# A change to a kernel

A Trainium2 kernel in raw Bass for eight cores. Each change is traced through the code before it is run; then its result is given, and at the end why.

## The inputs

From the reference program:

~~~python
kernel_name = 'mk_macaron_d1_jaxref_1024_c2f859'
def setup_inputs(seed: int = 0):
    np.random.seed(seed)
    _w = jnp.asarray
    def _L0_attn_setup():
        import jax, jax.numpy as jnp
        import numpy as np
        D_MODEL = 1024
        key = jax.random.key(seed)
        kx, kq, kk, kv = jax.random.split(key, 4)
        B, T, D = (4, 2048, D_MODEL)
        bound = np.sqrt(6.0 / D) / np.sqrt(3.0)
        x = jax.random.normal(kx, (B, T, D), dtype=jnp.float32)
        w_q = jax.random.uniform(kq, (D, D), jnp.float32, -bound, bound)
        w_k = jax.random.uniform(kk, (D, D), jnp.float32, -bound, bound)
        w_v = jax.random.uniform(kv, (D, D), jnp.float32, -bound, bound)
        return {'x': x, 'w_q': w_q, 'w_k': w_k, 'w_v': w_v}
    _L0_attn_in = _L0_attn_setup()
    def _L0_ffn_setup():
        import jax, jax.numpy as jnp
        import numpy as np
        EPS = 1e-05
        def _quantize(W):
            gamma = jnp.mean(jnp.abs(W))
            return jnp.clip(jnp.round(W / (gamma + EPS)), -1.0, 1.0)
        key = jax.random.key(seed)
        k_x, k_w1, k_b1, k_w2, k_b2 = jax.random.split(key, 5)
        n_embd = 1024
        d_ff = 4 * n_embd
        B, S = (4, 4096)
        bound1 = 1.0 / np.sqrt(n_embd)
        bound2 = 1.0 / np.sqrt(d_ff)
        x = jax.random.normal(k_x, (B, S, n_embd), dtype=jnp.float32)
        W1 = jax.random.uniform(k_w1, (d_ff, n_embd), jnp.float32, -bound1, bound1)
        b1 = jax.random.uniform(k_b1, (d_ff,), jnp.float32, -bound1, bound1)
        W2 = jax.random.uniform(k_w2, (n_embd, d_ff), jnp.float32, -bound2, bound2)
        b2 = jax.random.uniform(k_b2, (n_embd,), jnp.float32, -bound2, bound2)
        return {'x': x, 'W1': W1, 'b1': b1, 'W2': W2, 'b2': b2}
    _L0_ffn_in = _L0_ffn_setup()
    _d = {
        "L0_attn_x": _L0_attn_in["x"],
        "L0_attn_w_q": _L0_attn_in["w_q"],
        "L0_attn_w_k": _L0_attn_in["w_k"],
        "L0_attn_w_v": _L0_attn_in["w_v"],
        "L0_ffn_W1": _L0_ffn_in["W1"],
        "L0_ffn_b1": _L0_ffn_in["b1"],
        "L0_ffn_W2": _L0_ffn_in["W2"],
        "L0_ffn_b2": _L0_ffn_in["b2"],
    }
    _x0 = _d["L0_attn_x"]
    _d["L0_attn_x"] = jax.random.normal(jax.random.fold_in(jax.random.key(seed), 1), (16, 2048, 1024), dtype=_x0.dtype)
    del _x0
    return _d
~~~

## The kernel

This version passes the check below. Parts that the changes do not touch are left out, as marked.

~~~python
import numpy as np
import ml_dtypes
from contextlib import ExitStack
import concourse.bass as bass
import concourse.mybir as mybir
from concourse.bass_utils import run_bass_kernel_spmd
F32 = mybir.dt.float32
BF16 = mybir.dt.bfloat16
F16 = mybir.dt.float16
FP8 = mybir.dt.float8e4
ALU = mybir.AluOpType
ACTF = mybir.ActivationFunctionType
AX = mybir.AxisListType.X
D = 1024
DC = D // 128
T = 2048
NSEQ = 2
F = 4096
FC = F // 128
FS = F // 512
UT = 4
UPS = T // (UT * 128)
NU = NSEQ * UPS
EPS_LN = 1e-5
EPS_Q = 1e-5
N_CORES = 8
ORDER = [("FA", 0), ("AT", 0)]
for _c in range(NU - 1):
    ORDER += [("FA", _c + 1), ("FB", _c), ("AT", _c + 1)]
ORDER += [("FB", NU - 1)]
QUERIES = "Q0 Q1 Q2 Q3 Q4 Q5 Q6 A0 Q7 A1 V0 B0 "
ENTRY, ENTRIES = {}, []
for _kind, _c in ORDER:
    if (_kind, _c) not in (("FA", 0), ("AT", 0)):
        ENTRY[_kind, _c] = len(ENTRIES)
        ENTRIES += [("V", 0), ("V", 1)] if _kind == "AT" else [("P", _n) for _n in range(7)]
STEPS = (
    QUERIES + "S0 S1 S2 S3 A2 V1 B1 V2 A3 V3 B2 V4 V5 T0 B3 V6 T1 V7 O0 R0 T2 O1 T3 O2 X0 O3",
    QUERIES + "S0 S1 A2 V1 B1 V2 S2 A3 V3 B2 S3 V4 V5 B3 V6 T0 V7 T1 O0 R0 T2 O1 T3 O2 X0 O3",
    QUERIES + "S0 A2 V1 B1 S1 V2 A3 V3 B2 S2 V4 V5 B3 S3 V6 T0 V7 T1 R0 O0 T2 O1 T3 O2 X0 O3",
    QUERIES + "S0 A2 V1 B1 V2 S1 V3 A3 V4 B2 S2 V5 V6 B3 S3 T0 V7 T1 R0 O0 T2 O1 T3 O2 X0 O3",
# ... lines 42 to 53 stand in the diff
        "S3": ("A", (0, 2)), "A22": ("A", (0, 2)), "S4": ("Y", (0, 1))}
BLOCK = {"A11": (0, 0), "S1": (1, 1), "A12": (0, 0), "S2": (0, 1), "S3": (1, 1), "A22": (1, 0), "S4": (0, 1)}
OPENS = ("A11", "S1", "A12")
A_USES, Y_USES = (4, 1, 4, 1), (2, 2)
SEQ = [("P1", 0), ("P2", 0), ("P2", 1), ("P6", 0), ("P5", 0), ("P7", 0)]
for _q in range(1, FS):
    SEQ += [("P1", _q)] + ([("P2", _q + 1)] if _q + 1 < FS else [])
    SEQ += [("P4", _q - 1), ("P6", _q), ("P3", _q - 1), ("P5", _q), ("P7", _q)]
SEQ += [("F", 0), ("P4", FS - 1), ("P3", FS - 1)]
PIECES = (("P1",), ("P2",), ("P6", "P5", "P7"), ("P3", "P4"))
PIECE_END = {"P1": 0, "P2": 1, "P7": 2, "P3": 3}
W1_AT = {"P1": 0, "P2": 1, "P6": 2, "P5": 3, "P7": 4, "P3": 5, "P4": 6}
BLOCKS = [({"P1": "C11", "P7": "C22", "P3": "C12"}[n], q) for n, q in SEQ if n in ("P1", "P7", "P3")]
H_HALF = 1 + max(k for k, (n, q) in enumerate(BLOCKS) if q < FS // 2)
LN_AT = {}
for _i in range(4):
    _k = BLOCKS.index(("C11", 2 * _i))
    LN_AT[_k] = ("first", _i)
    LN_AT[_k + 1 if _i else _k] = ("second", _i) if _i else ("both", _i)
    LN_AT[_k + 3] = ("norm", _i)
    LN_AT[_k + 4] = ("turn", _i)
PASSES = 2 * NU - 1
class Ring:
    def __init__(self, n):
        self.c = [0] * n
        self.p = 0
    def take(self):
# ... lines 81 to 90 left out
    def more(self, uses):
        for b, n in enumerate(uses):
            self.c[b] += n
    def used(self, b):
        return self.c[b]
def products(A, Y):
    at = {}
    for q in range(FS):
        for n in ("P1", "P6", "P7", "P4"):
            at[n, q] = (q % 2, A.again(q % 2))
        at["P2", q] = (2 + q % 2, A.again(2 + q % 2))
        for n in ("P5", "P3"):
            at[n, q] = (q % 2, Y.again(q % 2))
    return at
def build_program():
    nc = bass.Bass("TRN2", target_bir_lowering=False, dynamic_dma_scratch_size=2048)
    x = nc.dram_tensor("x", [NSEQ * T, D], F32, kind="ExternalInput").ap()
    w1t = nc.dram_tensor("w1t", [16, 128, 2048], F32, kind="ExternalInput").ap()
    w2t = nc.dram_tensor("w2t", [16, 128, 2048], F32, kind="ExternalInput").ap()
    wqT = nc.dram_tensor("wqT", [128, DC, D], F32, kind="ExternalInput").ap()
    wkT = nc.dram_tensor("wkT", [2, 128, DC, 512], F32, kind="ExternalInput").ap()
    wv = nc.dram_tensor("wv", [2, 128, DC, 512], F32, kind="ExternalInput").ap()
    b1r = nc.dram_tensor("b1r", [128, FC], F32, kind="ExternalInput").ap()
    b2r = nc.dram_tensor("b2r", [128, D], F32, kind="ExternalInput").ap()
    idm = nc.dram_tensor("id128", [128, 128], BF16, kind="ExternalInput").ap()
    onesf = nc.dram_tensor("onesf", [128, 128], F32, kind="ExternalInput").ap()
    mask = nc.dram_tensor("mask", [128, 128], BF16, kind="ExternalInput").ap()
    out = nc.dram_tensor("out", [NSEQ * T, D], F32, kind="ExternalOutput").ap()
    w1b = nc.dram_tensor("w1b", [FS, 128, 4096], FP8, kind="Internal").ap()
    w1q = nc.dram_tensor("w1q", [FS, 128, 4096], FP8, kind="Internal").ap()
# ... lines 121 to 128 stand in the diff
        return ctx.enter_context(nc.sbuf_tensor(name, shape, dt))
    big = SB("big", [128, 16 * 2048], F32)
    big_bf = big.bitcast(BF16)
    big_h = big.bitcast(F16)
    big_f8 = big.bitcast(FP8)
    def slot(s):
        return big[:, s * 2048:(s + 1) * 2048]
    def w_slot(mat, j):
        if mat == 0 and j % 4 == 0:
            return hb_f[:, j // 4 * 2048:(j // 4 + 1) * 2048]
        return slot(SLOT[j] if mat == 1 else W1_SLOT[j])
    def w_sem(mat, j):
        if mat == 0 and j % 4 == 0:
            return dF[17 + j // 4], 16
        if mat == 0:
            return dF[W1_SLOT[j]], 16
        return dF[SLOT[j]], 32 if j >= 4 else 16
    V0, K0, AV0, XB0, X1 = 0, 4 * 4096, 8 * 4096, 10 * 4096, 11 * 2048
    def V_(j, lo, hi):
        return big_bf[:, V0 + j * D + lo:V0 + j * D + hi]
    def K_(ci, lo, hi):
        return big_bf[:, K0 + ci * T + lo:K0 + ci * T + hi]
    def AV_(h, ci, lo, hi):
        o = AV0 + h * 4096 + ci * 512
        return big_bf[:, o + lo:o + hi]
    rg = SB("rg", [128, 20480], FP8)
    rg_h = rg.bitcast(F16)
    tsum = rg_h[:, 0:3072].rearrange("p (k e) -> p k e", k=3)
    def W1S_(s, fh):
        o = 8192 + s * 4096 + fh * 2048
        return rg[:, o:o + 2048]
    def W1_(s):
        return rg[:, 8192 + s * 4096:8192 + (s + 1) * 4096]
    def W1P_(parity):
        o = 6144 + (1 - parity) * 7168
        return rg[:, o:o + 7168]
    def W2Q_(s):
        return rg[:, 0:8192] if s == 0 else big_f8[:, (12 + s) * 8192:(13 + s) * 8192]
    def W2_(fc, k):
        o = k * 4096 + fc % 8 * 512
        return W2Q_(fc // 8)[:, o:o + 512]
    WQT = big_bf[:, V0:V0 + 8192].rearrange("p (c d) -> p c d", c=DC)
    WKT = [big_bf[:, V0 + 8192 + hf * 4096:V0 + 8192 + (hf + 1) * 4096].rearrange("p (c d) -> p c d", c=DC)
           for hf in range(2)]
    def W2S_(r, fc):
        o = (13 + r) * 8192 + fc * 512
        return big_f8[:, o:o + 512]
    def WV_(c, h, ci):
        if c == 0:
            o = V0 + (1 + h) * 4096
# ... lines 179 to 185 stand in the diff
    def X_(c, i):
        if c % 2 == 0:
            return x03[:, i * D:(i + 1) * D]
        return big[:, X1 + i * D:X1 + (i + 1) * D]
    hb = SB("hb", [128, FC * 512], BF16)
    hb_f = hb.bitcast(F32)
    hb_t = hb[:, :].rearrange("p (f t) -> p f t", f=FC)
    def A_(i, j, pair):
        t = 2 * pair + i
        return hb_t[:, j * 16:(j + 1) * 16, t * 128:(t + 1) * 128]
    s3 = SB("s3", [128, 2, 16, 128], BF16)
    tb = s3.bitcast(FP8).reshape([128, 2, 4096])
    part = s3.bitcast(F32).reshape([128, 4, 2, 256])
    id_h = part.bitcast(F16).reshape([128, 4096])[:, 0:128]
    P1_PART, P7_PART = part[:, 0], part[:, 1]
    def P6_PART(q):
        return part[:, 2 + q % 2]
    def h_(fc, lo, hi):
        return hb[:, fc * 512 + lo:fc * 512 + hi]
    def hq_(q, fh, th):
        o = (4 * q + 2 * fh) * 512
        return hb[:, o:o + 1024].rearrange("p (s t) -> p s t", s=2)[:, :, th * 256:(th + 1) * 256]
    def Q_(co, lo, hi):
        return hb[:, co * 512 + lo:co * 512 + hi]
    def P_(i, lo, hi):
        return hb[:, 4096 + i * 2048 + lo:4096 + i * 2048 + hi]
    def PT_(i, lo, hi):
# ... lines 213 to 223 left out
    def xt_(kind, th, d):
        v = XT[kind == "FB"].rearrange("p (b c i) -> p b c i", c=DC, i=32)
# ... lines 226 to 228 left out
    xm = SB("xm", [128, D], BF16)
    xm_h = xm.bitcast(F16)
    ym = SB("ym", [128, D], BF16)
    ym_h = ym.bitcast(F16)
    b2h = SB("b2h", [128, D], F32)
# ... lines 234 to 247 left out
    rs = SB("rs", [128, UT, 4], F32)
    rsum = SB("rsum", [128, UT], F32)
    ri = SB("ri", [128, UT], F32)
    def PS(name):
        return ctx.enter_context(nc.psum_tensor(name, [128, 512], F32))
    pA = [PS(f"pA{i}") for i in range(4)]
    pY = [PS(f"pY{i}") for i in range(2)]
    pT = [PS(f"pT{i}") for i in range(2)]
    pTb = [t.bitcast(BF16) for t in pT]
    pTh = [t.bitcast(F16) for t in pT]
    pAb = [t.bitcast(BF16) for t in pA]
    def SEM(name):
        return ctx.enter_context(nc.semaphore(name))
    fullA = [SEM(f"fullA{i}") for i in range(4)]
    freeA = [SEM(f"freeA{i}") for i in range(4)]
    fullY = [SEM(f"fullY{i}") for i in range(2)]
    freeY = [SEM(f"freeY{i}") for i in range(2)]
    fullT = [SEM(f"fullT{i}") for i in range(2)]
    freeT = [SEM(f"freeT{i}") for i in range(2)]
    dC = SEM("dC")
    dB2 = SEM("dB2")
    dX = [SEM(f"dX{i}") for i in range(8)]
    dO = [SEM(f"dO{i}") for i in range(8)]
    dF = [SEM(f"dF{i}") for i in range(21)]
    dW1 = [[SEM(f"dW1{i}_{g}") for g in range(4)] for i in range(2)]
    dTS = [SEM(f"dTS{i}") for i in range(4)]
# ... lines 274 to 293 stand in the diff
    dAV = [SEM(f"dAV{i}") for i in range(2)]
    s_abs = SEM("s_abs")
    v_abs = SEM("v_abs")
    v_thr = SEM("v_thr")
    v_rnd = SEM("v_rnd")
    s_q = SEM("s_q")
    v_bn = SEM("v_bn")
    v_st = SEM("v_st")
    s_ln = SEM("s_ln")
    s_rs = SEM("s_rs")
    v_xm = SEM("v_xm")
    g_b2 = SEM("g_b2")
    v_cm = SEM("v_cm")
    v_ng = SEM("v_ng")
    v_rs = SEM("v_rs")
    v_ri = SEM("v_ri")
    def place(c):
        return c % UPS
    def x_sem(c, i):
        return (c % 2) * 4 + i
    def ln_index():
        at, n = {}, 0
        at["LN1", 0] = n
        n += UT
        for kind, c in ORDER:
            if kind == "FA" and c == 0:
                at["LN2", 0] = n
                n += UT
            elif kind == "AT" and c + 1 < NU:
                at["LN1", c + 1] = n
                n += UT
            elif kind == "FA":
                at["LN3", c - 1] = n
                n += UT
            elif kind == "FB" and c + 1 < NU:
                at["LN2", c + 1] = n
                n += UT
            elif kind == "AT":
                at["LN3", c] = n
                n += UT
        return at
# ... lines 335 to 340 left out
    def pass_of(kind, c):
        return [k for k in ORDER if k[0] != "AT"].index((kind, c)) - 1
    def tile_of(which, c, i):
        return LN[which, c] - 2 * UT + i
    def wait_turned(e, which, c):
        u = LN[which, c] // 4
        e.wait_ge(dT[u % 2], 64 * (u // 2))
    def sync_prog(e):
        A, Y = Ring(4), Ring(2)
        def load_x(c, i):
            e.dma_start(out=X_(c, i), in_=x[(c * UT + i) * 128:(c * UT + i + 1) * 128, :]
                        ).then_inc(dX[x_sem(c, i)], 16)
        def ln_write(which, c, i):
            n = tile_of(which, c, i)
            src, dst = (ym, lnk) if which == "LN2" else (ym_h, lnx)
            e.wait_ge(v_tr, n + 1)
            e.dma_start(out=dst[n // 4, (n % 4) * 4:(n % 4 + 1) * 4].rearrange("a j q e -> (a j) (q e)"),
                        in_=src[:, :]).then_inc(dWr, 16)
        def ln_read(which, c):
            n = tile_of(which, c, 0)
            if which == "LN2":
                src = lnk[n // 4]
                dst = xa_bf
            else:
                src = lnx[n // 4]
                dst = XT[which == "LN3"]
            e.wait_ge(dWr, 16 * (n + UT))
            for q in range(4):
                e.dma_start(out=dst[32 * q:32 * q + 32, 0:4096].rearrange("j (a e) -> j a e", a=16),
# ... lines 370 to 376 stand in the diff
            for j in range(16):
                if j == 6:
                    for i in range(UT):
                        load_x(0, i)
                    e.dma_start(out=b2h[:], in_=b2r).then_inc(dB2, 16)
                e.dma_start(out=w_slot(0, j), in_=w1t[j]).then_inc(w_sem(0, j)[0], 16)
            for k in range(4):
                load_w2(k, SLOT[k])
            k = 4
            for j in range(16):
                e.wait_ge(s_q, j + 1)
# ... lines 388 to 428 stand in the diff
            what, k = ENTRIES[n]
            s = 13 + n % 3
            if what == "P":
                e.dma_start(out=big_f8[:, s * 8192:(s + 1) * 8192], in_=w2s[k]).then_inc(dW2[n % 3], 16)
            else:
                e.dma_start(out=big_bf[:, s * 4096:(s + 1) * 4096], in_=wv_d[k].rearrange("p c d -> p (c d)")
                            ).then_inc(dW2[n % 3], 16)
        def load_w1(n, g):
            fs, to, sem = n % FS, W1P_(n % 2), dW1[n % 2][g]
            if g < 2:
                e.dma_start(out=to[:, g * 1024:(g + 1) * 1024], in_=w1b[fs, :, g * 1024:(g + 1) * 1024]
                            ).then_inc(sem, 16)
            elif g == 2:
                e.dma_start(out=to[:, 2048:5120], in_=w1q[fs, :, 0:3072]).then_inc(sem, 16)
            else:
                e.dma_start(out=to[:, 5120:6144], in_=w1q[fs, :, 3072:4096]).then_inc(sem, 16)
                e.dma_start(out=to[:, 6144:7168], in_=w1b[fs, :, 3072:4096]).then_inc(sem, 16)
        def hooks(kind, c):
            if kind == "FA":
                return ("LN3", c - 1) if c > 0 else None
            return ("LN2", c + 1) if c + 1 < NU else None
        def first_loads():
            e.wait_ge(dB, 96)
# ... lines 452 to 458 stand in the diff
            if kind == "FA" and c == 0:
                A.skip(FC)
                return
            at = products(A, Y)
            norm = hooks(kind, c)
            for name, q in SEQ:
                n = pass_of(kind, c) * FS + q + 2
                if name in PIECE_END:
                    b, u = at[name, q]
                    e.wait_ge(fullY[b] if name == "P3" else fullA[b], u)
                    if n < PASSES * FS:
                        load_w1(n, PIECE_END[name])
                if norm and name == "P7" and q % 2 == 1:
                    ln_write(*norm, q // 2)
        def attention(c):
            which, cc = next_norm(c)
            for kind, n in steps(c):
                if kind == "Q":
                    A.take()
                elif kind == "V":
                    b, u = Y.take()
                    if n % 4 == 3 and c > 0:
                        e.wait_ge(fullY[b], u)
                        load_entry(ENTRY["AT", c] + n // 4 + 3)
# ... lines 483 to 489 stand in the diff
                        first_loads()
                elif kind == "S":
                    A.skip(place(c) + 1)
                elif kind == "O":
                    (A, Y)[n % 2].skip(2)
        def ffn2(kind, c):
            if kind == "FA" and c == 0:
                A.skip(4)
                Y.skip(2)
                return
            def store(i, free, b, u):
                e.wait_ge(free[b], u)
                e.dma_start(out=out[(c * UT + i) * 128:(c * UT + i + 1) * 128, :], in_=X_(c, i)
                            ).then_inc(dO[x_sem(c, i)], 16)
            for q, name in enumerate(PRODUCTS):
                ring, full, free = {"A": (A, fullA, freeA), "Y": (Y, fullY, freeY)}[BANK[name][0]]
                (b0, b1) = BANK[name][1]
                u0 = ring.again(b0)
                u1 = ring.again(b1)
                e.wait_ge(full[b1], u1)
                load_entry(ENTRY[kind, c] + q + 3)
                if q == 0 and hooks(kind, c):
                    ln_read(*hooks(kind, c))
                if kind == "FB" and name == "A22":
                    store(1, free, b0, u0)
                    store(3, free, b1, u1)
# ... lines 516 to 524 left out
        for kind, c in ORDER:
# ... lines 526 to 534 left out
    def tensor_prog(e):
        A, Y, R = Ring(4), Ring(2), Ring(2)
# ... lines 537 to 542 left out
        def flipped(which, i, ps, idm):
# ... lines 544 to 546 left out
            for ci in range(DC):
# ... lines 548 to 555 left out
        def last_rows(i):
# ... lines 557 to 561 left out
            for ci in range(DC):
# ... lines 563 to 585 left out
        def product_a():
            e.wait_ge(dQ, 16)
            state["a"] = []
            for n in range(16):
                kb, hf = n % DC, n // DC
                if kb == 0:
                    e.wait_ge(dK[hf], 16)
# ... lines 593 to 595 left out
                for dc in range(DC):
                    m = e.matmul(pA[b][:], WQT[:, dc, kb * 128:(kb + 1) * 128], WKT[hf][:, dc, :],
                                 start=(dc == 0), stop=(dc == DC - 1))
                m.then_inc(fullA[b], 1)
                state["a"].append((b, u))
        def ffn1_direct():
            for b, u in state["rows"]:
                e.wait_ge(freeT[b], u)
            x8 = xa.rearrange("p (b c i) -> p b c i", c=DC, i=32)
            for fc in range(FC):
                if fc % 2 == 0:
                    e.wait_ge(s_q, fc // 2 + 1)
                w = W1S_(fc // 4 % 3, fc // 2 % 2)
                b, u = open_bank(A, freeA)
                for ci in range(DC):
                    o = ci * 256 + fc % 2 * 128
                    m = e.matmul(wide(pA[b], 512), w[:, o:o + 128], x8[:, :, ci, :],
                                 start=(ci == 0), stop=(ci == DC - 1))
# ... lines 614 to 616 left out
        def product1(name, q, at, kind, c):
            b, u = at[name, q]
            n = pass_of(kind, c) * FS + q
# ... lines 620 to 637 left out
        def ffn1(kind, c):
# ... lines 639 to 641 left out
            at = products(A, Y)
            transposed("LN1" if kind == "FA" else "LN3", c)
            for name, q in SEQ:
                if name == "F":
                    for p in (FS // 2 - 2, FS // 2 - 1):
                        b, u = at["P4", p]
                        e.wait_ge(freeA[b], u)
                    e.wait_ge(v_h, 3 * FS * pass_of(kind, c) + H_HALF)
                    product2(kind, c, 0, 0)
                else:
                    product1(name, q, at, kind, c)
# ... lines 653 to 655 left out
        def ffn2(kind, c):
            if kind == "FA" and c == 0:
# ... lines 658 to 667 left out
                for fc, i in order:
                    if fc % 2 == 0 and i == 0:
                        e.wait_ge(s_q, 16 + fc // 2 + 1)
# ... lines 671 to 687 left out
        def product2(kind, c, q, pair):
            name = PRODUCTS[q]
            m0 = state["ff2"]
            sums = {"S1": (1, 2), "S3": (3, 4), "S2": (5, 6), "S4": (7, 8)}
# ... lines 692 to 700 left out
            if name == "S1":
                lhs = s3[:, pair]
            else:
                lhs = A_(*{"A11": (0, 0), "S3": (1, 0), "A12": (0, 1), "S2": (0, 0),
                           "A22": (1, 1), "S4": (0, 1)}[name], pair)
# ... lines 706 to 710 left out
        def attention(c):
# ... lines 712 to 715 left out
            def queries(co):
                if co % 4 == 0 and c == 0:
                    for b, u in state["a"][co // 4 * DC + 4:(co // 4 + 1) * DC]:
                        e.wait_ge(freeA[b], u)
                b, u = open_bank(A, freeA)
                for ci in range(DC):
                    m = e.matmul(pA[b][:], AV_(co // 4, ci, co % 4 * 128, (co % 4 + 1) * 128),
                                 K_(ci, col, col + 512), start=(ci == 0), stop=(ci == DC - 1))
                m.then_inc(fullA[b], 1)
                exp_at["Q", co] = (b, u)
            def scores(i):
                for ch in range(p + 1):
# ... lines 728 to 730 left out
                    for ci in range(DC):
# ... lines 732 to 734 left out
                        m = e.matmul(pA[b][:, 0:w], Q_(ci, i * 128, (i + 1) * 128),
                                     K_(ci, ch * 512, ch * 512 + w),
                                     start=(ci == 0), stop=(ci == DC - 1 and ch < p))
# ... lines 738 to 740 left out
            def values(n):
# ... lines 742 to 748 left out
                for ci in range(DC):
                    m = e.matmul(pY[b][:], K_(ci, col + i * 128, col + (i + 1) * 128),
                                 WV_(c, dh, ci), start=(ci == 0), stop=(ci == DC - 1))
# ... lines 752 to 787 left out
            for kind, n in steps(c):
# ... lines 789 to 794 left out
                elif kind == "T":
# ... lines 796 to 803 left out
        for kind, c in ORDER:
# ... lines 805 to 811 left out
    def vector_prog(e):
        A, Y, R = Ring(4), Ring(2), Ring(2)
# ... lines 814 to 838 left out
        def scaled(which, c, i):
# ... lines 840 to 853 left out
            e.tensor_scalar(flat[:, :], X_(c, i), mv[:, n % 4, 0:1], rstd[:, n % 4:n % 4 + 1],
                            ALU.subtract, ALU.mult).then_inc(v_xm, 1)
        def turn(which, c, i):
# ... lines 857 to 861 left out
            e.transpose(turned[:, :].rearrange("p (q b i) -> p q b i", q=4, b=DC),
                        flat[:, :].rearrange("p (b q j) -> p q b j", b=DC, q=4)).then_inc(v_tr, 1)
        def operand_sums(kind, c):
# ... lines 865 to 870 left out
            if n == 0:
                e.wait_ge(g_t, 4)
                e.wait_ge(dB, 96)
            e.tensor_tensor(ts_(0), xt_(kind, 1, 0), xt_(kind, 0, 0), ALU.subtract).then_inc(v_t, 1)
            e.wait_ge(v_t, n + 1)
            e.tensor_tensor(ts_(1), xt_(kind, 1, 1), ts_(0), ALU.subtract).then_inc(v_t, 1)
            e.tensor_tensor(xt_(kind, 1, 0), xt_(kind, 1, 1), xt_(kind, 1, 0), ALU.subtract).then_inc(v_t, 1)
            e.wait_ge(v_t, n + 2)
            e.tensor_tensor(ts_(2), xt_(kind, 0, 1), ts_(1), ALU.subtract).then_inc(v_t, 1)
        def key_tiles(c):
            wait_turned(e, "LN2", c)
            keys = big_bf[:, K0:K0 + DC * T].rearrange("p (c t) -> p c t", c=DC)
            for i in range(UT):
                o = place(c) * 512 + i * 128
                e.tensor_copy(keys[:, :, o:o + 128].rearrange("p c (b i) -> p b c i", i=32),
                              xa_bf[:, i * 1024:(i + 1) * 1024].rearrange("p (b c i) -> p b c i", c=DC, i=32)
                              ).then_inc(v_k, 1)
        def first_keys(i):
            b, u = A.take()
            keys = big_bf[:, K0:K0 + DC * T].rearrange("p (c t) -> p c t", c=DC)
            e.wait_ge(fullA[b], u)
            e.tensor_copy(keys[:, :, i * 128:(i + 1) * 128], pAb[b][:, :].rearrange("p (c t) -> p c t", c=DC)
                          ).then_inc(freeA[b], 1)
        def last_rows(i):
            b, u = R.take()
            e.wait_ge(fullT[b], u)
            e.tensor_copy(XT[1][:, i * 1024:(i + 1) * 1024].rearrange("p (b c i) -> p c b i", c=DC, i=32),
                          pTh[b][:, :].rearrange("p (c b i) -> p c b i", c=DC, i=32)).then_inc(freeT[b], 1)
            state["last"].append((b, u))
        def first_rows():
            e.wait_ge(dC, 64)
            e.tensor_copy(id_h, id_sb[:]).then_inc(v_id, 1)
            def rows(i):
                b, u = R.take()
                e.wait_ge(fullT[b], u)
                e.tensor_copy(xa[:, i * 1024:(i + 1) * 1024].rearrange("p (b c i) -> p c b i", c=DC, i=32),
                              pTh[b][:, :].rearrange("p (c b i) -> p c b i", c=DC, i=32)).then_inc(freeT[b], 1)
            for i in range(2):
                stats("LN1", 0, i)
            for i in range(2):
                scaled("LN1", 0, i)
            for i in range(2):
                rows(i)
                stats("LN1", 0, i + 2)
                scaled("LN1", 0, i + 2)
            for i in range(2, UT):
                rows(i)
        def scale(mat):
            b, u = Y.take()
            e.wait_ge(fullY[b], u)
            e.reduce_sum(gs[:, mat:mat + 1], pY[b][:, 0:16], axis=AX).then_inc(freeY[b], 1)
            e.wait_ge(freeY[b], u)
            e.tensor_scalar(gm[:, mat:mat + 1], gs[:, mat:mat + 1], 1.0 / (D * F), EPS_Q,
                            ALU.mult, ALU.add).then_inc(v_thr, 1)
            e.wait_ge(v_thr, 2 * mat + 1)
            e.reciprocal(inv[:, mat:mat + 1], gm[:, mat:mat + 1]).then_inc(v_thr, 1)
            e.wait_ge(v_thr, 2 * mat + 2)
        def rounded(mat, j):
            e.tensor_scalar(w_slot(mat, j), w_slot(mat, j), inv[:, mat:mat + 1], MAGIC,
                            ALU.mult, ALU.add).then_inc(v_rnd, 1)
        def w1_sums(k):
# ... lines 932 to 941 stand in the diff
            e.wait_ge(v_w1, 4 * k + 1)
            e.tensor_tensor(s2, s1, f0[:, 0:1024], ALU.subtract, saturate=False).then_inc(v_w1, 1)
            e.wait_ge(v_w1, 4 * k + 3)
            e.tensor_tensor(s4, f0[:, 1024:2048], s2, ALU.subtract, saturate=False).then_inc(v_w1, 1)
        def sum_abs(k):
            sem, count = w_sem(1, k)
            e.wait_ge(sem, count)
            e.reduce_sum(gp[:, 1, k:k + 1], w_slot(1, k), axis=AX, apply_absolute_value=True
                         ).then_inc(v_abs, 1)
        def ffn1(kind, c):
            if kind == "FA":
                which, cc = "LN3", c - 1
                hooks = c > 0
            else:
                which, cc = "LN2", c + 1
                hooks = c + 1 < NU
            if kind == "FA" and c == 0:
                for j in range(3):
                    rounded(0, j)
                for fc in range(FC):
                    if fc == FC - 2:
                        for k in DVE_SUMS:
                            if k >= 12:
                                sum_abs(k)
                        scale(1)
                        rounded(1, 0)
# ... lines 968 to 978 left out
            at = products(A, Y)
            done = 3 * FS * pass_of(kind, c)
            def block(name, q, extra, f_half, t_half, ready):
                nonlocal done
                b, u = at[name, q]
                free, full, ps = (freeY, fullY, pY) if name in ("P5", "P3") else (freeA, fullA, pA)
                e.wait_ge(full[b], u)
                xb, xu = at[ready, q]
# ... lines 987 to 993 left out
            for k, (name, q) in enumerate(BLOCKS):
# ... lines 995 to 998 left out
                else:
                    block("P3", q, P6_PART(q), 0, 1, "P6")
                if hooks and k in LN_AT:
                    what, i = LN_AT[k]
                    {"first": stats_first, "second": stats_second, "both": stats, "norm": scaled, "turn": turn
                     }[what](which, cc, i)
            e.wait_ge(v_h, done)
        def ffn2(kind, c):
            if kind == "FA" and c == 0:
                for j in range(2, 16):
                    rounded(1, j)
                    if j in (5, 9, 13):
                        w1_sums((j - 5) // 4)
                for i in range(UT):
                    ring, free, full, ps = ((A, freeA, fullA, pA), (A, freeA, fullA, pA),
                                            (Y, freeY, fullY, pY), (R, freeT, fullT, pT))[i]
                    e.wait_ge(g_b2, b2_index(kind, c, i))
                    marks = []
                    for dh in range(2):
                        b, u = ring.take()
                        e.wait_ge(full[b], u)
                        xt = X_(c, i)[:, dh * 512:(dh + 1) * 512]
                        e.scalar_tensor_tensor(xt, ps[b][:], 0.5, xt, ALU.mult, ALU.add).then_inc(free[b], 1)
                        marks.append((free, b, u))
                    state["y_of"][c, i] = marks
                    if i > 0:
                        first_keys(i - 1)
# ... lines 1026 to 1034 stand in the diff
            state["ff2"] += 1
            last = {}
            def add(name, pair):
                i, k = BLOCK[name]
                ring, free, full, ps = {"A": (A, freeA, fullA, pA), "Y": (Y, freeY, fullY, pY)}[BANK[name][0]]
                b = BANK[name][1][pair]
                u = ring.again(b)
                if (pair, i, k) in last:
                    f, fb, fu = last[pair, i, k]
                    e.wait_ge(f[fb], fu)
                e.wait_ge(full[b], u)
                xt = X_(c, 2 * pair + i)[:, k * 512:(k + 1) * 512]
                e.scalar_tensor_tensor(xt, ps[b][:], 0.5, xt, ALU.mult, ALU.add).then_inc(free[b], 1)
                last[pair, i, k] = (free, b, u)
            for b in range(4):
                e.wait_ge(freeA[b], A.used(b))
            for pair in range(2):
                e.tensor_tensor(s3[:, pair], A_(1, 0, pair), A_(1, 1, pair), ALU.add).then_inc(v_s, 1)
            for pair in range(2):
                e.wait_ge(v_s, m0 + pair + 1)
                e.tensor_tensor(A_(1, 0, pair), A_(0, 0, pair), A_(1, 0, pair), ALU.subtract).then_inc(v_s, 1)
            for pair in range(2):
                e.wait_ge(g_b2, b2_index(kind, c, 2 * pair + 1))
                add("A11", pair)
                e.wait_ge(v_s, m0 + 4)
                e.tensor_tensor(A_(0, 0, pair), s3[:, pair], A_(0, 0, pair), ALU.subtract).then_inc(v_s, 1)
            for pair in range(2):
                add("S1", pair)
# ... lines 1063 to 1066 left out
            for pair in range(2):
                add("A12", pair)
                e.wait_ge(v_s, m0 + 5 + pair)
                e.tensor_tensor(A_(0, 1, pair), A_(0, 1, pair), A_(0, 0, pair), ALU.subtract).then_inc(v_s, 1)
            for pair in range(2):
                add("S2", pair)
            for pair in range(2):
                add("S3", pair)
            for pair in range(2):
                add("A22", pair)
# ... lines 1077 to 1081 left out
        def attention(c):
# ... lines 1083 to 1137 left out
            for kind, n in steps(c):
# ... lines 1139 to 1144 left out
                elif kind == "T":
# ... lines 1146 to 1160 left out
        for kind, c in ORDER:
# ... lines 1162 to 1166 left out
    def b2_index(kind, c, i):
# ... lines 1168 to 1174 left out
        return seq.index((kind, c)) * UT + i + 1
    def scalar_prog(e):
        A, Y = Ring(4), Ring(2)
# ... lines 1178 to 1195 left out
        def quantize(mat, j):
            e.wait_ge(v_rnd, 16 * mat + j + 1)
            if mat == 0:
                src = w_slot(mat, j)
                fs = j // 2
                dst = W1S_(fs % 3, j % 2)
                if fs >= 3:
                    e.wait_ge(fullA[3], fs - 2)
                    e.wait_ge(dS1[fs % 3], 16 * (fs // 3))
            else:
                src = w_slot(mat, j).rearrange("p (f k d) -> p f k d", f=2, k=2)
                dst = W2Q_(j // 4).rearrange("p (k f d) -> p f k d", k=2, f=8)[:, j % 4 * 2:j % 4 * 2 + 2]
                if j >= 4:
                    e.wait_ge(s_q, 16 + j - 3)
            e.activation(dst, src, ACTF.Sign, bias=mag_ap, saturate=False).then_inc(s_q, 1)
        def ffn1(kind, c):
# ... lines 1212 to 1225 left out
            at = products(A, Y)
            def kept(name, q, dst, f_half, func):
                b, u = at[name, q]
# ... lines 1229 to 1233 left out
            if pass_of(kind, c) == 0:
                for i in range(4):
                    e.wait_ge(dTS[i], 16 * FS // 4)
            for name, q in SEQ:
                if name == "P1":
                    if q > 0:
                        b, u = at["P2", q - 1]
                        e.wait_ge(freeA[b], u)
                    kept("P1", q, P1_PART, 0, ACTF.Identity)
                elif name == "P6":
                    if q > 1:
                        b, u = at["P3", q - 2]
                        e.wait_ge(freeY[b], u)
                    kept("P6", q, P6_PART(q), 0, ACTF.Identity)
                elif name == "P7":
                    if q > 0:
                        b, u = at["P5", q - 1]
# ... lines 1251 to 1296 left out
        def product_a():
            A.skip(UT - 1)
            for n in range(16):
                kb, hf = n % DC, n // DC
# ... lines 1301 to 1304 left out
                e.activation(AV_(hf, kb, 0, 512), pA[b][:], ACTF.Copy, scale=1.0 / 32.0
# ... lines 1306 to 1309 left out
                            in_=wv_d[h].rearrange("p c d -> p (c d)")).then_inc(dAV[h], 16)
        for dst, src in ((id_sb, idm), (mask_sb, mask), (ones_sb, onesf), (b1_sb, b1r)):
            e.dma_start(out=dst[:], in_=src).then_inc(dC, 16)
        e.wait_ge(g_h, 1)
        for j in range(16):
            sum_abs(0, j)
            if j >= 6 and j < 6 + UT:
                inv_std("LN1", 0, j - 6)
        Y.skip(1)
        for kind, c in ORDER:
            if kind == "AT":
                attention(c)
            else:
                ffn1(kind, c)
                ffn2(kind, c)
                if kind == "FA" and c == 0:
                    product_a()
    def gpsimd_prog(e):
        def add_b2(which, c):
            for i in range(UT):
                e.wait_ge(v_xm, LN[which, c] + i + 1)
                e.tensor_tensor(X_(c, i), X_(c, i), b2h[:], ALU.add).then_inc(g_b2, 1)
        e.memset(mag_t[:], -MAGIC)
        e.memset(eps_t[:], EPS_LN).then_inc(g_h, 1)
        e.wait_ge(dB2, 16)
        e.tensor_scalar(b2h[:], b2h[:], 0.5, None, ALU.mult).then_inc(g_h, 1)
# ... lines 1336 to 1357 stand in the diff
            elif kind == "AT":
                add_b2("LN3", c)
            elif kind == "FA" and c > 0:
                add_b2("LN3", c - 1)
    g_h = SEM("g_h")
    eps_t = SB("eps_t", [128, 1], F32)
    eps_ap = eps_t[:]
    mag_t = SB("mag_t", [128, 1], F32)
    mag_ap = mag_t[:]
    with nc.Block() as block:
        block.sync(sync_prog)
        block.gpsimd(gpsimd_prog)
        block.vector(vector_prog)
        block.scalar(scalar_prog)
        block.tensor(tensor_prog)
    ctx.close()
    return nc
def make_in_maps(L0_attn_x, L0_attn_w_q, L0_attn_w_k, L0_attn_w_v,
                 L0_ffn_W1, L0_ffn_b1, L0_ffn_W2, L0_ffn_b2, n_cores=N_CORES):
    xfull = np.asarray(L0_attn_x, np.float32)
    shared = {
        "w1t": np.ascontiguousarray(np.asarray(L0_ffn_W1, np.float32).T
                                    .reshape(DC, 128, 16, 256).transpose(2, 1, 0, 3).reshape(16, 128, 2048)),
        "w2t": np.ascontiguousarray(np.asarray(L0_ffn_W2, np.float32).T
                                    .reshape(16, 2, 128, D).transpose(0, 2, 1, 3).reshape(16, 128, 2048)),
        "wqT": np.ascontiguousarray(np.asarray(L0_attn_w_q, np.float32).T
                                    .reshape(DC, 128, D).transpose(1, 0, 2)),
        "wkT": np.ascontiguousarray(np.asarray(L0_attn_w_k, np.float32).T
                                    .reshape(DC, 128, 2, 512).transpose(2, 1, 0, 3)),
        "wv": np.ascontiguousarray(np.asarray(L0_attn_w_v, np.float32)
                                   .reshape(DC, 128, 2, 512).transpose(2, 1, 0, 3)),
        "b1r": np.ascontiguousarray(np.asarray(L0_ffn_b1, np.float32).reshape(FC, 128).T),
        "b2r": np.ascontiguousarray(np.broadcast_to(
            np.asarray(L0_ffn_b2, np.float32).reshape(1, D), (128, D))),
# ... lines 1392 to 1396 left out
    return [{"x": np.ascontiguousarray(xfull[c * NSEQ:(c + 1) * NSEQ].reshape(NSEQ * T, D)), **shared}
            for c in range(n_cores)]
def kernel(L0_attn_x, L0_attn_w_q, L0_attn_w_k, L0_attn_w_v,
# ... lines 1400 to 1403 left out
    res = run_bass_kernel_spmd(nc, in_maps, core_ids=list(range(N_CORES)))
    outs = [np.asarray(r["out"]) for r in res.results]
    return np.concatenate(outs, axis=0).reshape(16, 2048, 1024)
~~~

## The check

Each version is built for the chip and then run in the instruction-level simulator with its race detector on. The run must end, and the outputs must be finite and agree with the reference within bounds. A version can fail by a data race, a semaphore race, a deadlock, NaN or inf, wrong values, a read of memory that it has not written, or a refusal by the build. The simulator fills memory that was never written with NaN and refuses most reads of bytes that still belong to an earlier tile. The race detector takes semaphore waits and drains, with what follows from them, as order. Queue order serves between TensorE's matmuls and transposes, except in the row-tile case below; on another engine it does not order a compute instruction's write after an earlier compute instruction's read, whatever the distance. It also counts as data races, when nothing orders them, two engines on one PSUM bank and 32-partition quadrant, reads included; two matmuls from different row tiles of one tiling mode into one bank and quadrant; and two Pool instructions in which different Q7 cores both read or both write the same 16 partitions, the cores being counted from each operand's start partition. A wait on an engine's compute instruction covers its earlier compute instructions. Most reads of SBUF or PSUM bytes last written under another tensor's name are refused, padding included.

## Change 1, to the kernel above

~~~diff
--- before.py
+++ after.py
@@ -42,12 +42,12 @@
 )
 LAST = ("Q0 Q1 Q2 Q3 Q4 Q5 Q6 Q7 V0 S0 V1 V2 S1 V3 V4 S2 V5 V6 S3 T0 V7 T1 "
         "O0 A0 T2 B0 O1 A1 P0 T3 B1 O2 A2 P1 B2 O3 A3 B3 P2 P3 X0")
-FREED = [11] + list(range(11))
+FREED = [0, 1, 2, 3, 11] + list(range(4, 11))
 SLOT = [13, 14, 15, 12] + FREED
 W1_SLOT = {j: FREED[j // 4 * 3 + j % 4 - 1] for j in range(16) if j % 4}
 MAGIC = 1.5 * 2 ** 23
 SUM_ORDER = [5, 6, 7, 0, 1, 2, 3, 4]
-SUM_SLOT = [SUM_ORDER[k % 3] % 3 for k in range(FS)]
+SUM_SLOT = [SUM_ORDER[k % 3] % 3 for k in range(6)]
 DVE_SUMS = (3, 7, 11, 15)
 PRODUCTS = ("A11", "S1", "A12", "S2", "S3", "A22", "S4")
 BANK = {"A11": ("A", (0, 2)), "S1": ("Y", (0, 1)), "A12": ("A", (1, 3)), "S2": ("A", (0, 2)),
@@ -121,8 +121,6 @@
     lnx = nc.dram_tensor("lnx", [3 * NU, 16, 32, 4, 256], F16, kind="Internal").ap()
     lnk = nc.dram_tensor("lnk", [3 * NU, 16, 32, 4, 256], BF16, kind="Internal").ap()
     w2s = nc.dram_tensor("w2s", [7, 128, 16 * 512], FP8, kind="Internal").ap()
-    wq_d = nc.dram_tensor("wq_d", [128, DC, D], BF16, kind="Internal").ap()
-    wk_d = nc.dram_tensor("wk_d", [2, 128, DC, 512], BF16, kind="Internal").ap()
     wv_d = nc.dram_tensor("wv_d", [2, 128, DC, 512], BF16, kind="Internal").ap()
     ctx = ExitStack()
     def SB(name, shape, dt):
@@ -179,7 +177,12 @@
         else:
             o = (13 + (ENTRY["AT", c] + h) % 3) * 4096
         return big_bf[:, o + ci * 512:o + (ci + 1) * 512]
-    tb2 = big_f8[:, 10 * 8192:11 * 8192].rearrange("p (a d) -> p a d", a=2)
+    spare = big_f8[:, 2 * K0:2 * K0 + 2 * DC * T].rearrange("p (c b) -> p c b", c=DC)[:, :, 1024:3072]
+    tb2 = [big_f8[:, 80 * 1024:88 * 1024].rearrange("p (c b) -> p c b", c=4), spare[:, 0:4]]
+    def RL_(k):
+        if k < 6:
+            return W1_(SUM_SLOT[k]).rearrange("p (f b) -> p f b", f=2)
+        return spare[:, 2 * k - 8:2 * k - 6]
     def W2B_(j, k, piece):
         return W2Q_(2 * j + piece)[:, k * 4096:(k + 1) * 4096]
     x03 = SB("x03", [128, 4 * D], F32)
@@ -274,20 +277,18 @@
     v_w1 = SEM("v_w1")
     dWr = SEM("dWr")
     v_id = SEM("v_id")
-    dRL = [SEM(f"dRL{i}") for i in range(3)]
+    dRL = [SEM(f"dRL{i}") for i in range(5)]
     v_tr = SEM("v_tr")
     v_t = SEM("v_t")
     v_k = SEM("v_k")
     v_h = SEM("v_h")
     dS1 = [SEM(f"dS1{i}") for i in range(3)]
-    dGQ = SEM("dGQ")
-    dGK = [SEM(f"dGK{i}") for i in range(2)]
     dT = [SEM(f"dT{i}") for i in range(2)]
     dGV = SEM("dGV")
     dQ = SEM("dQ")
     dK = [SEM(f"dK{i}") for i in range(2)]
     dB = SEM("dB")
-    dTB = SEM("dTB")
+    dTB = [SEM(f"dTB{i}") for i in range(2)]
     dW2 = [SEM(f"dW2{i}") for i in range(3)]
     g_t = SEM("g_t")
     v_s = SEM("v_s")
@@ -370,7 +371,8 @@
                             in_=src[:, :, q, :].rearrange("a j e -> j a e")).then_inc(dT[n // 4 % 2], 16)
         def sides_out(n, at):
             e.wait_ge(g_t, 2 * (n + 1))
-            e.dma_start(out=w2s[PRODUCTS.index(at)], in_=tb2.rearrange("p a d -> p (a d)")).then_inc(dTB, 16)
+            e.dma_start(out=w2s[PRODUCTS.index(at)].rearrange("p (c b) -> p c b", c=4), in_=tb2[n % 2]
+                        ).then_inc(dTB[n % 2], 16)
         def load_w2(k, s):
             e.dma_start(out=slot(s), in_=w2t[k]).then_inc(dF[s], 16)
         def start():
@@ -388,41 +390,40 @@
                 if j % 4:
                     load_w2(k, SLOT[k])
                     k += 1
-                if j % 2 == 1:
-                    fs = j // 2
+                for fs in {15: (FS - 3, FS - 2, FS - 1)}.get(j, (j // 2,) if j % 2 and j // 2 < FS - 3 else ()):
                     e.dma_start(out=w1b[fs], in_=W1_(fs % 3)).then_inc(dS1[fs % 3], 16)
+            def reload(k):
+                fs = SUM_ORDER[k]
+                e.wait_ge(dS1[fs % 3], 16 * len([f for f in range(FS) if f % 3 == fs % 3]))
+                e.dma_start(out=RL_(k), in_=w1b[fs].rearrange("p (f b) -> p f b", f=2)).then_inc(dRL[k - 3], 16)
             def sums_out(k):
                 e.wait_ge(v_w1, 4 * (k + 1))
                 e.dma_start(out=w1q[SUM_ORDER[k]], in_=sum_buffer(k)).then_inc(dTS[k % 4], 16)
-                if k + 3 < FS:
-                    fs = SUM_ORDER[k + 3]
-                    e.wait_ge(dS1[fs % 3], 16 * len([f for f in range(FS) if f % 3 == fs % 3]))
-                    e.dma_start(out=W1_(SUM_SLOT[k]), in_=w1b[fs]).then_inc(dRL[k % 3], 16)
             sums_out(0)
+            reload(3)
+            sums_out(1)
+            reload(4)
             e.wait_ge(s_q, 16 + 9)
-            e.wait_ge(dGQ, 16)
-            e.dma_start(out=WQT, in_=wq_d).then_inc(dQ, 16)
-            for hf in range(2):
-                e.wait_ge(dGK[hf], 16)
-                e.dma_start(out=WKT[hf], in_=wk_d[hf]).then_inc(dK[hf], 16)
-            sums_out(1)
             for i in range(UT):
                 load_x(1, i)
             sums_out(2)
+            reload(5)
             e.wait_ge(s_q, 32)
+            reload(6)
+            reload(7)
             for j, k, at in ((0, 0, "A11"), (1, 0, "A12"), (1, 1, "S4")):
                 for piece in range(2):
                     e.dma_start(out=w2s[PRODUCTS.index(at), :, piece * 4096:(piece + 1) * 4096],
                                 in_=W2B_(j, k, piece)).then_inc(dB, 16)
             sides_out(0, "S3")
+            sums_out(3)
             sides_out(1, "S1")
-            for k in range(3, FS):
+            for k in range(4, FS):
                 sums_out(k)
             for i in range(4):
                 e.wait_ge(dTS[i], 16 * FS // 4)
             for g in range(4):
                 load_w1(0, g)
-            sides_out(2, "S2")
         def load_entry(n):
             if n >= len(ENTRIES):
                 return
@@ -452,7 +453,9 @@
             e.wait_ge(g_t, 4)
             for g in range(4):
                 load_w1(1, g)
-            e.wait_ge(dTB, 64)
+            sides_out(3, "A22")
+            for i in range(2):
+                e.wait_ge(dTB[i], 32)
             for n in range(3):
                 load_entry(n)
         def ffn1(kind, c):
@@ -483,7 +486,7 @@
                 elif kind == "B" and c + 1 < NU:
                     ln_write(which, cc, n)
                     if c == 0 and n == 1:
-                        sides_out(3, "A22")
+                        sides_out(2, "S2")
                 elif kind == "R":
                     ln_read(which, cc)
                     if c == 0:
@@ -932,10 +935,10 @@
             if k == 0:
                 e.wait_ge(fullA[3], FC // 4)
             if k >= 3:
-                e.wait_ge(dRL[k % 3], 16 * (k // 3))
+                e.wait_ge(dRL[k - 3], 16)
             if k >= 4:
                 e.wait_ge(dTS[k % 4], 16 * (k // 4))
-            f0, f1 = W1_(SUM_SLOT[k])[:, 0:2048], W1_(SUM_SLOT[k])[:, 2048:4096]
+            f0, f1 = RL_(k)[:, 0], RL_(k)[:, 1]
             s2, s1, s3_, s4 = [sum_buffer(k)[:, m * 1024:(m + 1) * 1024] for m in range(4)]
             e.tensor_tensor(s1, f1[:, 0:1024], f1[:, 1024:2048], ALU.add, saturate=False).then_inc(v_w1, 1)
             e.tensor_tensor(s3_, f0[:, 0:1024], f1[:, 0:1024], ALU.subtract, saturate=False).then_inc(v_w1, 1)
@@ -1026,9 +1029,10 @@
                     stats("LN2", 0, i)
                     scaled("LN2", 0, i)
                 A.skip(5)
+                w1_sums(3)
                 first_keys(UT - 1)
                 A.skip(11)
-                for k in range(3, FS):
+                for k in range(4, FS):
                     w1_sums(k)
                 return
             m0 = 8 * state["ff2"]
@@ -1336,22 +1340,24 @@
         e.wait_ge(g_h, 2)
         add_b2("LN1", 0)
         e.wait_ge(dF[SLOT[15]], 32)
-        e.dma_start(out=wq_d, in_=wqT).then_inc(dGQ, 16)
-        for hf in range(2):
-            e.dma_start(out=wk_d[hf], in_=wkT[hf]).then_inc(dGK[hf], 16)
         for dh in range(2):
             e.dma_start(out=wv_d[dh], in_=wv[dh]).then_inc(dGV, 16)
+        e.wait_ge(s_q, 16 + 6)
+        e.dma_start(out=WQT, in_=wqT).then_inc(dQ, 16)
+        for hf in range(2):
+            e.wait_ge(s_q, 16 + 7 + hf)
+            e.dma_start(out=WKT[hf], in_=wkT[hf]).then_inc(dK[hf], 16)
         e.wait_ge(s_q, 32)
-        n = 0
-        for at, plus, minus in (("S3", (1, 1), (0, 1)), ("S1", (0, 1), (0, 0)), ("S2", (1, 1), None),
-                                ("A22", (1, 0), None)):
-            if n > 0:
-                e.wait_ge(dTB, 16 * n)
+        for n, (plus, minus) in enumerate((((1, 1), (0, 1)), ((0, 1), (0, 0)), ((1, 1), None), ((1, 0), None))):
+            if n == 2:
+                e.wait_ge(v_w1, 4 * FS)
+            if n >= 2:
+                e.wait_ge(dTB[n % 2], 16)
             for piece in range(2):
-                x1 = W2B_(*minus, piece) if minus else tb2[:, piece]
-                e.tensor_tensor(tb2[:, piece], W2B_(*plus, piece), x1, ALU.subtract, saturate=False
-                                ).then_inc(g_t, 1)
-            n += 1
+                half = slice(2 * piece, 2 * piece + 2)
+                x1 = W2B_(*minus, piece).rearrange("p (c b) -> p c b", c=2) if minus else tb2[1 - n % 2][:, half]
+                e.tensor_tensor(tb2[n % 2][:, half], W2B_(*plus, piece).rearrange("p (c b) -> p c b", c=2), x1,
+                                ALU.subtract, saturate=False).then_inc(g_t, 1)
         for kind, c in ORDER:
             if kind == "AT" and c + 1 < NU:
                 add_b2("LN1", c + 1)
~~~

### Trace

1. Hunks in order.
   - FREED is permuted, so SLOT and W1_SLOT move. SUM_SLOT shrinks to six entries.
   - DRAM `wq_d` and `wk_d` go.
   - `tb2` becomes two buffers, and `spare` and `RL_(k)` appear.
   - `dRL` has 5 semaphores and `dTB` has 2. `dGQ` and `dGK` go.
   - `sides_out` alternates buffers. The `w1b` stores of fs 5, 6, 7 move to j=15. `reload` is split out, and the sync order changes.
   - `first_loads` gains `sides_out(3,"A22")`. The hook at B1 becomes `sides_out(2,"S2")`.
   - `w1_sums` reads `RL_`, and `w1_sums(3)` moves earlier on Vector.
   - Pool loads WQT and WKT itself, and its subtraction loop has new waits.

2. Slots. FREED = [0,1,2,3,11,4,...,10], so w2 j=4..7 sit in slots 0..3, j=8 in 11, j=9..12 in 4..7 and j=13..15 in 8..10. W1_SLOT[1]=0, [5]=3, [6]=11, [15]=10. The load loop pairs the k-th w2 with the same FREED entry (j=1 with k=4, both slot 0; j=15 with k=15, both slot 10), so `w_sem` counts of 16 then 32 hold. `load_x(1,i)` fills slots 11 and 12. Their last contents, j=8 and j=3, are consumed at s_q 25, which sync waits for.

3. WQT and WKT. WQT is bytes 0..16383 of `big`, slots 0 and 1 (j=4, 5). Pool waits `s_q, 16 + 6`, so quantize j=0..5 is done. WKT[0] is slot 2 (j=6, wait 23) and WKT[1] is slot 3 (j=7, wait 24). Each wait matches its last reader exactly. The fp32 to bf16 cast is issued from Pool, and the Trainium skill's DMA page allows a cast only there. PE waits `dQ, 16` and `dK[hf], 16`, which these loads now raise.

4. Delayed stores. Does quantize wait for a store not yet issued? fs=5 needs dS1[2]>=16 (store 2), fs=6 needs dS1[0]>=32 (stores 0, 3) and fs=7 needs dS1[1]>=32 (stores 1, 4). All of these are issued at j<=9. At j=15 stores 5, 6, 7 follow s_q 16. No deadlock.

5. Reloads. k=3 puts fs 0 in W1_ slot 2, k=4 fs 1 in slot 0 and k=5 fs 2 in slot 1. `sums_out(k-3)` has already waited for v_w1, so the Vector reads are over. The store of the old contents is a different matter: reload(3) waits dS1[0]=48 (stores 0, 3, 6), while slot 2 is read by store 5. Store 5 precedes store 6 on the sync queue, but the DMA page says completion is not FIFO per issuing engine. The removed lines had the same wait and destination, and this pairing passed there, so the diff does not make it worse. It remains a small doubt.

6. `spare` is K rows c=0..7, bytes 1024..3071 of each 4096. tb2[1] is c 0..3, RL_(6) c 4..5 and RL_(7) c 6..7: disjoint. `first_keys` writes tokens 0..511, bytes 0..1023: disjoint. Slots 4..7 last held j=9..12. reload(6), reload(7) and Pool's writes all follow s_q 32. Each shape is 8192 bytes or 2x2048, matching its source.

7. Does `key_tiles(1)` (bytes 1024..2047) meet these? It waits dT of LN2,1, whose `ln_read` sync issues after `first_loads`' `dTB[i], 32` and after every `sums_out` wait. That orders the spare's readers before it.

8. Sync and Vector cycle. `sums_out(3)` follows `sides_out(1)` (g_t>=4). `w1_sums(3)` needs only dRL[0]. `w1_sums(7)` needs dTS[3]>=16, raised by `sums_out(3)`. Pool's n=0, 1 need no v_w1. No cycle. `sum_buffer` is in left-out lines.

9. Pool loop, trip by trip.
   - n=0 writes tb2[0] from W2B(1,1) and W2B(0,1).
   - n=1 writes tb2[1] from W2B(0,1) and W2B(0,0).
   - n=2 waits `v_w1, 32` and `dTB[0], 16`, reads tb2[1] and writes tb2[0]. Is n=1's output covered? v_w1=32 follows `w1_sums(7)`, which waited dTS[3]>=16. That DMA was issued after sync saw g_t>=4, so n=1 is complete. dTB[0]>=16 frees tb2[0] from `sides_out(0)`. Closed.

10. n=3 waits only `dTB[1], 16`. It reads tb2[0] (written by n=2) and writes tb2[1] (read by n=2). What satisfies dTB[1]>=16? `sides_out(1)` alone, whose own wait is g_t>=4. `sides_out(3)` also raises dTB[1] but needs g_t>=8, so it comes after n=3. The n=2 pieces are g_t 5 and 6, and no Pool wait names g_t or anything after it.

11. By pieces, n=2 piece 0 reads `tb2[1][:, 0:2]`, and two instructions later n=3 piece 0 writes those bytes. Piece 1 does the same on 2:4. The check says queue order on an engine other than TensorE does not order a write after an earlier read, whatever the distance. The read of tb2[0] after n=2's write has no wait either. The removed code waited `dTB, 16 * n`, so at n=3 it waited for the S2 store, issued after g_t>=6. The new per-buffer count loses that edge.

12. Could sync supply it indirectly? `sides_out(2)` at B1 waits g_t>=6 but raises dTB[0], which n=3 does not wait for. dTB[1] has stood at 16 since `sides_out(1)`. Nothing closes this.

13. Values otherwise: S2 = W(1,1) - S1 and A22 = W(1,0) - S2, stored through `PRODUCTS.index`, are right if order holds. `first_loads` waits for both dTB at 32 before slots 13..15 are overwritten. `load_w1(1,g)` covers rg 6144..13311, and g_t>=4 suffices because, besides tb2, n=2, 3 read only slots 14 and 15.

14. Weighing: the missing order between Pool trips 2 and 3 holds on every schedule, as a write after read on tb2[1] and also a read after write on tb2[0]. Each Q7 core works on its own partitions in turn, so values would probably survive, but the detector takes waits and drains as order. The doubt in step 5 ranks below it. The forecast is a data race on tb2.

Verdict before the run: it fails with a data race (chance of passing: 8 in 100).

### Result

The version failed with a data race.

~~~text
RaceCondition: Single-core race (core 0)
READ(big) without proper synchronization with prior op WRITE(big) which is Pool instruction #19, but this READ is only synchronized with Pool instructions through #18.
Prior Instruction I-1899 :  PL TensorTensor out=[dt.float8e4@big_set+33792:[[131072, 128], [4096, 2], [1, 2048]]] in=[dt.float8e4@rg_set+4096:[[20480, 128], [1, 4096]], dt.float8e4@rg_set:[[20480, 128], [1, 4096]]] op=AluOpType.subtract  update:S[g_t]++1
Current Instruction I-1903 :  PL TensorTensor out=[dt.float8e4@big_set+81920:[[131072, 128], [1, 4096]]] in=[dt.float8e4@big_set+118784:[[131072, 128], [1, 4096]], dt.float8e4@big_set+33792:[[131072, 128], [4096, 2], [1, 2048]]] op=AluOpType.subtract  update:S[g_t]++1
~~~

## Trying a fix

I-1903 is Pool's n=2, piece 0: it reads tb2[1] at big+33792, written by I-1899 (#19), n=1, piece 0. Order reaches only #18, n=0's last piece. The wait `v_w1, 4 * FS` leads through `w1_sums(7)` and dTS[3] to `sums_out(3)`, but sync issues that between `sides_out(0, "S3")` and `sides_out(1, "S1")`, so it carries g_t>=2, not 4. `dTB[0]` at 16 also gives only 2. The change set this off by replacing `e.wait_ge(dTB, 16 * n)` with per-buffer counts. The same slip stands at n=3, whose `dTB[1]` count carries g_t>=4 while it reads n=2's tb2[0] and overwrites tb2[1]. Each trip needs its predecessor complete: g_t>=2*n before the pieces, which keeps both buffers and the new sync order.

~~~diff
--- before.py
+++ after.py
@@ -1353,4 +1353,5 @@
                 e.wait_ge(v_w1, 4 * FS)
             if n >= 2:
+                e.wait_ge(g_t, 2 * n)
                 e.wait_ge(dTB[n % 2], 16)
             for piece in range(2):
~~~

At n=2 the wait g_t>=4 completes both S1 pieces; at n=3 g_t>=6 completes both S2 pieces, closing the read of tb2[0] and the rewrite of tb2[1]. The counts come from earlier Pool instructions, so no cycle arises, and the dTB waits still protect the stores' reads. The stopped run never reached the later stores and `first_loads`; an overlap through left-out definitions there is the main risk, but the printed regions and waits agree. Chance of passing: 87 in 100.

The patched version passed the check.

The run confirms that `e.wait_ge(g_t, 2 * n)` closes both trip pairs together, not each alone; the patched version was not run on a chip. It cures the fault and keeps every part of the change. "Each trip needs its predecessor complete" is false: n=1 reads neither buffer, and at n=2 and n=3 piece 0 needs only the earlier trip's piece 0. The possible overlap with the earlier piece 1 is given up.

## Why change 1 failed

The deciding rule is the check's: queue order is not order on Pool, so a read of an earlier Pool write needs a wait that reaches that write, or a drain. Before the change, `dTB, 16 * n` waited at n=2 for the S1 store, which sync issued after `g_t` >= 4.

Chip: unclear, not run. The operands of these pieces start at partition 0, so each core rereads its own partitions; the Trainium skill's GPSIMD page warns about a different core's writes.

The trace in hindsight. Right outcome by a wrong pair: steps 10 to 12 decided on trips 2 and 3, while the message names trips 1 and 2, which step 9 had closed.
Step 1, "stores of fs 5, 6, 7 move to j=15": the store of fs 7 was already issued at j=15, so only those of fs 5 and 6 move; the verdict does not turn on it.
Step 8, "`sums_out(3)` follows `sides_out(1)` (g_t>=4)": it precedes it, after `sides_out(0)`, which waits `g_t` >= 2.
Step 9, "issued after sync saw g_t>=4, so n=1 is complete": sync had seen only 2, which proves n=0.
The missing order of steps 10 to 12 is real in the code though not the one reported; the patched version waits for `g_t` >= 6 there. Step 5's doubt raised nothing in the patched version's run, which keeps those lines. Step 14's "values would probably survive" is a guess.

To carry over. When one DMA semaphore is split per buffer, recheck each trip that reads the other buffer or overwrites one that an earlier trip read, and trace any indirect chain to the exact issue order on the queue, since one swapped call can lower the count it proves.
